# A change to a kernel

A Trainium2 kernel in Tile for eight cores. Each change is traced through the code before it is run; then its result is given, and at the end why.

## The inputs

From the reference program:

~~~python
kernel_name = 'mk_adaln_d1_jaxref_r4_a8c630'
_drawn_inputs = setup_float32
def setup_float32(seed: int=0):
    np.random.seed(seed)
    _w = jnp.asarray
    def _L0_attn_setup():
        import jax, jax.numpy as jnp
        import numpy as np
        B, S, DIM = (2, 512, 256)
        H, DH = (16, 64)
        WIN = 128
        key = jax.random.key(0)
        k1, k2, k3 = jax.random.split(key, 3)
        x = jax.random.normal(k1, (B, S, DIM), dtype=jnp.float32)
        Wqkv = jax.random.normal(k2, (DIM, 3 * H * DH), dtype=jnp.float32) * DIM ** (-0.5)
        Wout = jax.random.normal(k3, (H * DH, DIM), dtype=jnp.float32) * (H * DH) ** (-0.5)
        return {'x': x, 'Wqkv': Wqkv, 'Wout': Wout}
    _L0_attn_in = _L0_attn_setup()
    def _L0_ffn_setup():
        import math
        import jax, jax.numpy as jnp
        import numpy as np
        B, L, D, FF, E, K = (4, 512, 256, 1024, 8, 2)
        CAPACITY_FACTOR = 1.25
        T = B * L
        CAP = math.ceil(CAPACITY_FACTOR * T * K / E)
        key = jax.random.key(0)
        ks = jax.random.split(key, 7)
        return {'h': jax.random.normal(ks[0], (B, L, D), dtype=jnp.float32), 'gate_w': 0.02 * jax.random.normal(ks[1], (E, D), dtype=jnp.float32), 'gate_b': jnp.zeros((E,), dtype=jnp.float32), 'W1': 0.02 * jax.random.normal(ks[2], (E, D, FF), dtype=jnp.float32), 'b1': jnp.zeros((E, FF), dtype=jnp.float32), 'W2': 0.02 * jax.random.normal(ks[3], (E, FF, D), dtype=jnp.float32), 'b2': jnp.zeros((E, D), dtype=jnp.float32)}
    _L0_ffn_in = _L0_ffn_setup()
    _L0_c = _w((lambda *s: np.random.randn(*s).astype(np.float32) * 0.05)(2, 256))
    _L0_wmod = _w((lambda *s: np.random.randn(*s).astype(np.float32) * 0.05)(256, 6 * 256) * 256 ** (-0.5))
    _d = {'L0_attn_x': _L0_attn_in['x'], 'L0_attn_Wqkv': _L0_attn_in['Wqkv'], 'L0_attn_Wout': _L0_attn_in['Wout'], 'L0_ffn_gate_w': _L0_ffn_in['gate_w'], 'L0_ffn_gate_b': _L0_ffn_in['gate_b'], 'L0_ffn_W1': _L0_ffn_in['W1'], 'L0_ffn_b1': _L0_ffn_in['b1'], 'L0_ffn_W2': _L0_ffn_in['W2'], 'L0_ffn_b2': _L0_ffn_in['b2'], 'L0_c': _L0_c, 'L0_wmod': _L0_wmod}
    _x0 = _d['L0_attn_x']
    _d['L0_attn_x'] = jax.random.normal(jax.random.fold_in(jax.random.key(0), 1), (2, 2048, 256), dtype=_x0.dtype)
    del _x0
    return _d
def setup_float32(seed=0):
    import zlib
    import numpy as np
    out = dict(_drawn_inputs(seed))
    spreads = {'L0_ffn_gate_b': (0.0, 0.8), 'L0_ffn_b1': (0.0, 0.8), 'L0_ffn_b2': (0.0, 0.8)}
    factors = {'L0_ffn_gate_w': 5.811, 'L0_ffn_W1': 7.522, 'L0_ffn_W2': 6.024}
    for name, (base, spread) in spreads.items():
        noise = np.random.default_rng([zlib.crc32(name.encode()), seed]).standard_normal(out[name].shape)
        drawn = base * np.exp(spread * noise) if base else spread * noise
        out[name] = jnp.asarray(drawn.astype(out[name].dtype))
    for name, factor in factors.items():
        out[name] = (out[name] * factor).astype(out[name].dtype)
    return out
def setup_inputs():
    return {k: jnp.asarray(v).astype(jnp.bfloat16) for k, v in setup_float32(0).items()}
~~~

## The kernel

This version passes the check below. Parts that the changes do not touch are left out, as marked.

~~~python
import concourse.bass as bass
import concourse.tile as tile
from concourse import mybir
BF = mybir.dt.bfloat16
HF = mybir.dt.float16
F32 = mybir.dt.float32
U32 = mybir.dt.uint32
I32 = mybir.dt.int32
ACTF = mybir.ActivationFunctionType
ALU = mybir.AluOpType
AX = mybir.AxisListType
ENG = mybir.EngineType
# ... lines 13 to 18 left out
def kernel(tc, ins, outs):
# ... lines 20 to 28 left out
    with tc.sbuf_pool(name="const", bufs=1) as cp, tc.sbuf_pool(name="work", bufs=2) as wp, \
            tc.psum_pool(name="ps", bufs=1) as pp:
        bufs = {"s": 4, "a": 3, "acc": 1}
        def psum(tag, shape, dt, name):
            return pp.tile(shape, dt, name=name, tag=tag, bufs=bufs[tag])
        nc.scalar.preload_act_table_set("natural_log_exp_and_others")
        x_sb = cp.tile([128, 5, 256], BF, name="x_sb")
        hs = ((q_s * 4 + 15) % 16) * 128
        x_mine = lambda i: x[0, bass.ds(q_s * 512 + i * 256, 256), :].rearrange("(n p) d -> p n d", p=128)
        nc.sync.dma_start(out=x_sb[:, 1:3, :], in_=x_mine(0))
        nc.sync.dma_start(out=x_sb[:, 0, :], in_=x[0, bass.ds(hs, 128), :])
        nc.sync.dma_start(out=x_sb[:, 3:5, :], in_=x_mine(1))
        cT = cp.tile([128, 2], BF, name="cT")
        nc.scalar.dma_start(out=cT[:], in_=c[0, :].rearrange("(k p) -> p k", p=128))
        wmod_sb = cp.tile([128, 2, 1536], BF, name="wmod_sb")
        wmod_r = wmod[:, :].rearrange("(k p) e -> p k e", p=128)
        nc.scalar.dma_start(out=wmod_sb[:, :, 0:512], in_=wmod_r[:, :, 0:512])
# ... lines 46 to 49 left out
        nc.sync.dma_start(out=wmod_sb[:, :, 512:1536], in_=wmod_r[:, :, 512:1536])
        wout_sb = cp.tile([128, 8, 256], BF, name="wout_sb")
        nc.sync.dma_start(out=wout_sb[:], in_=Wout[:, :].rearrange("(k p) e -> p k e", p=128))
# ... lines 53 to 55 left out
        nc.sync.dma_start(out=gbias[:], in_=gate_b[:].rearrange("(o e) -> o e", o=1).to_broadcast([128, 8]))
        b1n = cp.tile([128, 128], BF, name="b1n")
        nc.sync.dma_start(out=b1n[0:64, :], in_=b1[:, :].rearrange("e (f p) -> (e f) p", p=128))
        b2n = cp.tile([8, 256], BF, name="b2n")
        nc.sync.dma_start(out=b2n[:], in_=b2[:, :])
        w1_sb = cp.tile([128, 8, 2, 1024], BF, name="w1_sb")
        w2_sb = cp.tile([128, 8, 8, 256], BF, name="w2_sb")
# ... lines 63 to 70 stand in the diff
        def warm(n):
            for i in range(n):
                nc.tensor.matmul(wps_[:], lhsT=wz[:, 0:128], rhs=wz[:], start=True, stop=True)
        warm(6)
        pid_v = nc.vector.partition_id()
        ones_f = cp.tile([128, 128], F32, name="ones_f")
        nc.gpsimd.memset(ones_f[:], 1.0)
        ident = cp.tile([128, 128], F32, name="ident")
        nc.gpsimd.affine_select(out=ident[:], in_=ones_f[:], compare_op=ALU.is_equal, fill=0.0, base=0,
# ... lines 80 to 83 left out
        nc.gpsimd.affine_select(out=tri_b[:], in_=ones_b[:], compare_op=ALU.is_ge, fill=0.0, base=0,
# ... lines 85 to 96 left out
        flag = cp.tile([128, 1], F32, name="flag")
        nc.vector.tensor_copy(flag[:], ptab[:, bass.ds(pid_v, 1)])
# ... lines 99 to 105 left out
        nc.vector.tensor_scalar(out=fmask[:], in0=flag[:], scalar1=-1.0, scalar2=1e30, op0=ALU.add, op1=ALU.mult)
# ... lines 107 to 110 left out
        eps_t = cp.tile([128, 1], F32, name="eps_t")
        nc.vector.memset(eps_t[:], 1e-5)
# ... lines 113 to 117 left out
        nc.scalar.activation(out=ce[:], in_=cT[:], func=ACTF.Exp, scale=-1.0)
        nc.vector.tensor_scalar(out=ce[:], in0=ce[:], scalar1=1.0, scalar2=None, op0=ALU.add)
        nc.vector.reciprocal(out=ce[:], in_=ce[:])
        sc = cp.tile([128, 2], F32, name="sc")
        nc.vector.tensor_tensor(out=sc[:], in0=cT[:], in1=ce[:], op=ALU.mult)
        scB = cp.tile([128, 2, 128], BF, name="scB")
        nc.vector.tensor_copy(scB[:], sc[:].unsqueeze(2).to_broadcast([128, 2, 128]))
        modT = cp.tile([128, 6, 2], F32, name="modT")
        def mod_cols(m0, m1):
            modp = psum("a", [128, 512], F32, "modp")
            for m in range(m0, m1):
                for k in range(2):
                    nc.tensor.matmul(modp[:, m:m + 1], lhsT=wmod_sb[:, k, m * 128:(m + 1) * 128], rhs=scB[:, k, 0:1],
                                     start=(k == 0), stop=(k == 1))
            nc.vector.tensor_copy(modT[:].rearrange("p a b -> p (a b)")[:, m0:m1], modp[:, m0:m1])
# ... lines 133 to 199 stand in the diff
        nc.gpsimd.memset(v_sb[:, :, :, 64:65], 1.0)
        nc.gpsimd.tensor_scalar(out=v_sb[:, 0, :, 64:65], in0=v_sb[:, 0, :, 64:65], scalar1=flag[:, 0:1], scalar2=None,
                                op0=ALU.mult)
        def v_half(j, hf):
            ps = psum("a", [128, 512], F32, "vps")
# ... lines 205 to 218 stand in the diff
            for k in range(2):
                nc.tensor.matmul(ps[:, 0:256], lhsT=wqkv_sb[:, k, p * 128:(p + 1) * 128], rhs=hT[:, k, 128 + q0:384 + q0],
                                 start=(k == 0), stop=(k == 1))
            nc.scalar.copy(out=qT[:, p, q0:q0 + 256], in_=ps[:, 0:256])
            k0, k1 = (0, 384) if hf == 0 else (384, 640)
            ps = psum("a", [128, 512], F32, "kps")
            for k in range(2):
                nc.tensor.matmul(ps[:, 0:k1 - k0], lhsT=wqkv_sb[:, k, 1024 + p * 128:1024 + (p + 1) * 128], rhs=hT[:, k, k0:k1],
                                 start=(k == 0), stop=(k == 1))
            nc.vector.tensor_copy(kT[:, p, k0:k1], ps[:, 0:k1 - k0])
        rec_all = cp.tile([128, 2, 8, 2, 2], F32, name="rec_all")
        def attn_scores(hf, p):
            pss = [psum("s", [128, 512], F32, "sps%d" % h) for h in range(2)]
            for (j, i0, i1, s0) in ((0, 0, 1, 0), (1, 0, 2, 1), (2, 1, 2, 3)):
                for h in range(2):
                    r = slice(h * 64, h * 64 + 64)
                    nc.tensor.matmul(pss[h][:, s0 * 128:(s0 + i1 - i0) * 128],
                                     lhsT=kT[r, p, (2 * hf + j) * 128:(2 * hf + j + 1) * 128],
                                     rhs=qT[r, p, (2 * hf + i0) * 128:(2 * hf + i1) * 128], start=True, stop=True)
            pt = wp.tile([128, 2, 2, 2, 128], HF, name="pt", bufs=4)
            for h in range(2):
                nc.scalar.activation(out=pt[:, h].rearrange("p b c d -> p (b c d)"), in_=pss[h][:], func=ACTF.Exp, scale=0.125)
            for b in range(2):
                sgn = 1 if b == 0 else -1
                nc.gpsimd.affine_select(out=pt[:, :, :, b, :], in_=pt[:, :, :, b, :], compare_op=ALU.is_ge, fill=0.0,
# ... lines 244 to 246 left out
        def attn_av(hf, p, pt):
            ops = psum("a", [128, 2, 2, 65], F32, "ops")
# ... lines 249 to 253 left out
            rec = rec_all[:, hf, p].unsqueeze(3)
            nc.vector.reciprocal(out=rec, in_=ops[:, :, :, 64:65])
            o = wp.tile([128, 2, 128], HF, name="o", bufs=4)
            nc.vector.tensor_tensor(out=o[:].rearrange("q i (h d) -> q i h d", d=64),
                                    in0=ops[:, :, :, 0:64], in1=rec.to_broadcast([128, 2, 2, 64]), op=ALU.mult)
            return o
        def attn_tr(hf, p, o):
            tp = psum("a", [128, 256], HF, "otp")
# ... lines 262 to 271 stand in the diff
                nc.tensor.matmul(acc[:, i, :], lhsT=oT[:, i * 128:(i + 1) * 128], rhs=woutg[:, p, :],
                                 start=(p == 0 and i == 0), stop=(p == 7 and i == 1), skip_group_check=True)
        def sums_in_range(hf):
            rec = rec_all[:, hf].rearrange("p a b c -> p (a b c)")
            cl = wp.tile([128, 32], F32, name="cl", bufs=1)
            nc.vector.tensor_scalar(out=cl[:], in0=rec, scalar1=1.0 / 32768.0, scalar2=64.0, op0=ALU.max, op1=ALU.min)
            eq = wp.tile([128, 32], F32, name="eq", bufs=1)
            nc.vector.tensor_tensor(out=eq[:], in0=cl[:], in1=rec, op=ALU.is_equal)
            yield
            ps = psum("a", [1, 32], F32, "okp")
            nc.tensor.matmul(ps[:], lhsT=one_c[:], rhs=eq[:], start=True, stop=True)
            yield
            ok = wp.tile([1, 1], I32, name="ok")
            nc.vector.tensor_reduce(out=ok[:], in_=ps[:], op=ALU.min, axis=AX.X)
            yield
            yield nc.values_load_multi_w_load_instructions(ok[0:1, 0:1], min_val=0, max_val=128,
                                                           skip_runtime_bounds_check_because="a count of 128 rows")[1][0]
        def attend_safe(hf, acc):
            bank, bank2 = [psum("s", [128, 512], F32, "bank%d" % i) for i in range(2)]
            ss = wp.tile([128, 512], F32, name="ss", tag="ohw", bufs=1)
            ptt = wp.tile([128, 512], HF, name="ptt", tag="ohw2", bufs=1)
            o = wp.tile([128, 2, 128], F32, name="so", tag="yb", bufs=1)
            col = wp.tile([128, 4], F32, name="col", bufs=1)
            mx, rc = col[:, 0:2], col[:, 2:4]
            nc.tensor.matmul(acc[:].rearrange("p a b -> p (a b)"), lhsT=wz[:, 0:128], rhs=wz[:], start=True, stop=True)
            qp = wp.tile([128, 256], HF, name="qp", tag="hm0", bufs=2)
            kp = wp.tile([128, 384], HF, name="kp", tag="hm2", bufs=2)
            vp = wp.tile([128, 3, 130], HF, name="vp", tag="hm4", bufs=2)
            wo = wp.tile([128, 256], HF, name="wo", tag="hm6", bufs=2)
            with tc.For_i(0, 8) as p:
# ... lines 302 to 304 left out
                nc.vector.tensor_copy(wo[:], woutg[:, bass.ds(p, 1), :].rearrange("p o d -> p (o d)"))
                for i in range(2):
# ... lines 307 to 314 left out
                    if kb == 0:
                        nc.vector.tensor_scalar(out=s3[:, :, 0:128], in0=s3[:, :, 0:128], scalar1=fmask[:, 0:1], scalar2=None, op0=ALU.add)
                    for base, sgn in ((-1, 1), (128, -1)):
                        nc.gpsimd.affine_select(out=s3, in_=s3, compare_op=ALU.is_ge, fill=-1e30, base=base,
                                                pattern=[[0, 2], [sgn, 256]], channel_multiplier=-sgn)
                    nc.vector.tensor_reduce(out=mx, in_=s3, op=ALU.max, axis=AX.X)
                    nc.vector.tensor_scalar(out=mx, in0=mx, scalar1=-0.125, scalar2=None, op0=ALU.mult)
                    for h in range(2):
                        nc.scalar.activation(out=s3[:, h, :], in_=s3[:, h, :], func=ACTF.Exp, scale=0.125, bias=mx[:, h:h + 1])
# ... lines 324 to 331 left out
                    nc.vector.reciprocal(out=rc.unsqueeze(2), in_=av[:, :, 64:65])
                    nc.vector.tensor_tensor(out=o[:, i, :].rearrange("p (h d) -> p h d", h=2), in0=av[:, :, 0:64],
                                            in1=rc.unsqueeze(2).to_broadcast([128, 2, 64]), op=ALU.mult)
# ... lines 335 to 337 left out
                for i in range(2):
                    nc.tensor.matmul(acc[:, i, :], lhsT=ptt[:, i * 128:(i + 1) * 128], rhs=wo[:],
                                     start=False, stop=True, skip_group_check=True)
        gwm = cp.tile([128, 2, 8], F32, name="gwm")
        cstB = cp.tile([128, 8], F32, name="cstB")
        b1f = cp.tile([128, 8, 8], F32, name="b1f")
        b2g = cp.tile([8, 256], BF, name="b2g")
# ... lines 345 to 378 stand in the diff
        lg = cp.tile([128, 4, 8], F32, name="lg")
        def post(hf, acc):
            bl = slice(2 * hf, 2 * hf + 2)
            nc.vector.tensor_tensor(out=x1[:, bl, :], in0=acc[:], in1=x_sb[:, 1 + 2 * hf:3 + 2 * hf, :], op=ALU.add)
            yield
            st = wp.tile([128, 2, 6], F32, name="st")
            mv = wp.tile([128, 2, 2], F32, name="mv")
# ... lines 386 to 391 left out
            rs2 = wp.tile([128, 2], F32, name="rs2")
            nc.scalar.activation(out=rs2[:], in_=mv[:, :, 1], func=ACTF.Ln, bias=eps_t[:, 0:1])
            yield
            nc.scalar.activation(out=rs2[:], in_=rs2[:], func=ACTF.Exp, scale=-0.5)
            yield
            yield
            for i in range(2):
                nc.vector.tensor_scalar(out=h2n[:, 2 * hf + i, :], in0=x1[:, 2 * hf + i, :], scalar1=mv[:, i, 0:1],
                                        scalar2=rs2[:, i:i + 1], op0=ALU.subtract, op1=ALU.mult)
                yield
            hm_ = wp.tile([128, 2, 256], F32, name="hmod", bufs=1)
            nc.gpsimd.tensor_tensor(out=hm_[:], in0=h2n[:, bl, :], in1=cbR[:].unsqueeze(1).to_broadcast([128, 2, 256]), op=ALU.mult)
            nc.gpsimd.tensor_tensor(out=h2b[:, bl, :], in0=hm_[:], in1=sbR[:].unsqueeze(1).to_broadcast([128, 2, 256]), op=ALU.add)
            yield
            tq = psum("a", [128, 512], F32, "tq")
# ... lines 407 to 410 left out
            h2T = wp.tile([128, 512], F32, name="h2T", bufs=1)
            nc.scalar.copy(out=h2T[:], in_=tq[:])
# ... lines 413 to 415 left out
            lp = psum("a", [128, 512], F32, "lp")
# ... lines 417 to 422 left out
            nc.vector.tensor_tensor(out=lg[:, bl, :], in0=lp[:, 0:16].rearrange("p (i e) -> p i e", i=2),
                                    in1=cstB[:].unsqueeze(1).to_broadcast([128, 2, 8]), op=ALU.add)
# ... lines 425 to 432 left out
        def routing(hf):
# ... lines 434 to 440 left out
            nc.vector.tensor_tensor(out=oh[:, bl, 0:2, :], in0=ix[:, bl, 0:2].unsqueeze(3).to_broadcast([128, 2, 2, 8]),
                                    in1=iota8[:].unsqueeze(1).unsqueeze(1).to_broadcast([128, 2, 2, 8]), op=ALU.is_equal)
            yield
            nc.vector.tensor_tensor(out=oh[:, bl, 2, :], in0=oh[:, bl, 0, :], in1=oh[:, bl, 1, :], op=ALU.add)
            yield
            yield
            ps = psum("a", [128, 512], F32, "cps")
# ... lines 448 to 460 left out
            inc = wp.tile([128, 8], F32, name="inc")
            nc.vector.tensor_tensor_scan(out=inc[:], data0=n_e, data1=zero8[:], initial=0.0, op0=ALU.add, op1=ALU.add)
# ... lines 463 to 466 left out
            sl = wp.tile([128, 2, 8], F32, name="sl")
            nc.vector.tensor_tensor(out=sl[:], in0=cc[:, 0:2, 16:24], in1=inc[:].unsqueeze(1).to_broadcast([128, 2, 8]), op=ALU.add)
            yield
            sl2 = wp.tile([128, 2, 2, 8], F32, name="sl2")
            nc.vector.tensor_tensor(out=sl2[:], in0=sl[:].unsqueeze(2).to_broadcast([128, 2, 2, 8]), in1=oh[:, bl, 0:2, :], op=ALU.mult)
            yield
            nc.vector.tensor_reduce(out=slot[:, bl, :], in_=sl2[:], op=ALU.add, axis=AX.X)
            yield
        def probs():
            ex = wp.tile([128, 4, 8], F32, name="ex", bufs=1)
            nc.vector.tensor_tensor(out=ex[:], in0=m8[:], in1=m8[:, :, 0:1].to_broadcast([128, 4, 8]), op=ALU.subtract)
            yield
            nc.scalar.activation(out=ex[:], in_=ex[:], func=ACTF.Exp)
            yield
            yield
            se = wp.tile([128, 4, 1], F32, name="se", bufs=1)
            nc.vector.tensor_reduce(out=se[:], in_=ex[:], op=ALU.add, axis=AX.X)
            yield
            nc.vector.reciprocal(out=se[:], in_=se[:])
            yield
            nc.vector.tensor_tensor(out=prb[:], in0=ex[:, :, 0:2], in1=se[:].to_broadcast([128, 4, 2]), op=ALU.mult)
            yield
        ybT = [cp.tile([128, 2, 768], BF, name="ybT%d" % h) for h in range(2)]
        ytiles = []
        engs = {"pe": (nc.tensor, ENG.PE), "act": (nc.scalar, ENG.Activation), "dve": (nc.vector, ENG.DVE)}
# ... lines 492 to 495 left out
        consts = {key: nc.values_load_multi_w_load_instructions(one_i[0:1, :], engines=[et], min_val=1, max_val=256,
                                                                skip_runtime_bounds_check_because=why)[1]
                  for key, (_, et) in engs.items()}
        def y_psum(tag):
            y = psum(tag, [128, 2, 256], F32, "y_" + tag)
            nc.tensor.matmul(y[:].rearrange("p a b -> p (a b)"), lhsT=wz[:, 0:128], rhs=wz[:], start=True, stop=True)
            ytiles.append(y)
        chain = []
        def fill():
            while chain:
                try:
                    next(chain[0])
                    return
                except StopIteration:
                    chain.pop(0)
        class Experts:
# ... lines 512 to 515 left out
            def load(self):
                hf = self.hf
                self.posr = wp.tile([128, 2, 8], F32, name="posr")
                nc.vector.tensor_tensor(out=self.posr[:], in0=cc_[hf][:, 0:2, 16:24], in1=oh[:, 2 * hf:2 * hf + 2, 2, :], op=ALU.mult)
                ld = lambda r, et, lo, hi: nc.values_load_multi_w_load_instructions(
                    nb[hf][0:1, r, :], engines=[et], min_val=lo, max_val=hi, skip_runtime_bounds_check_because=why)[1]
                self.ns = {key: ld(0, engs[key][1], 1, 256) for key in ("dve", "pe", "act")}
                self.base = ld(1, ENG.Activation, 0, 512)
            def pick(self, e):
                for key in ("dve", "pe", "act"):
                    eng = engs[key][0]
                    one, step = consts[key]
                    n = self.ns[key][e]
                    r = (e % 4) * 2
                    self.shp[key, e] = eng.shape_register(r)
                    if key == "act":
                        eng.move_shape([self.shp[key, e]], [[(one, n)]])
                    elif key == "pe":
                        self.shp["pe0", e] = eng.shape_register(r + 1)
                        eng.move_shape([self.shp[key, e], self.shp["pe0", e]], [[(one, n)], [(0, n)]])
                    else:
                        self.shp["dve2", e] = eng.shape_register(r + 1)
                        eng.move_shape([self.shp[key, e], self.shp["dve2", e]], [[(one, n)], [(step, 2), (one, n)]])
                sdve = self.shp["dve", e]
                self.ohe[e] = []
                for i in range(2):
                    o = wp.tile([128, 256], BF, name="ohe%d" % i, bufs=3)
                    nc.vector.tensor_scalar(out=o[:].shape_from_register(sdve), in0=iota1[:].shape_from_register(sdve),
                                            scalar1=self.posr[:, i, e:e + 1], scalar2=None, op0=ALU.is_equal)
                    self.ohe[e].append(o)
            def gather(self, e):
                hf, spe = self.hf, self.shp["pe", e]
                ps = psum("a", [128, 2, 256], F32, "xps")
                ohe = self.ohe.pop(e)
                for k in range(2):
                    for i in range(2):
                        nc.tensor.matmul(ps[:, k, :].shape_from_register(spe), lhsT=h2b[:, 2 * hf + i, k * 128:(k + 1) * 128],
                                         rhs=ohe[i][:].shape_from_register(spe), start=(i == 0), stop=(i == 1))
                xg = wp.tile([128, 2, 256], BF, name="xg", bufs=3)
                s2 = self.shp["dve2", e]
                nc.vector.tensor_copy(xg[:].shape_from_register(s2), ps[:].shape_from_register(s2))
                self.xg[e] = xg
            def mm1(self, e, f0):
# ... lines 559 to 561 left out
                for f in (f0, f0 + 2):
# ... lines 563 to 574 left out
                    if on_act:
                        for j in range(2):
                            nc.scalar.activation(out=m[:, j, :].shape_from_register(sact), in_=o[:, j, :].shape_from_register(sact),
                                                 func=ACTF.Relu, bias=b1f[:, e, f + j:f + j + 1])
                            fill()
                    else:
                        nc.vector.tensor_scalar(out=m[:].shape_from_register(sdve2), in0=o[:].shape_from_register(sdve2),
                                                scalar1=0.0, scalar2=None, op0=ALU.max)
                        fill()
                        fill()
# ... lines 585 to 590 left out
            def store(self, e):
                nc.scalar.copy(out=ybT[self.hf][:, :, bass.ds(self.base[e], 256)], in_=ytiles[e % 2][:])
            def step(self, e):
                if e + 2 < 8:
                    self.pick(e + 2)
                if e + 1 < 8:
                    self.gather(e + 1)
                if e < 8:
                    self.mm1(e, 0)
                if 0 <= e - 2:
                    self.store(e - 2)
                if 0 <= e - 1 < 8:
                    self.mm2(e - 1, 0)
                if e < 8:
                    self.mm1(e, 4)
                if 0 <= e - 1 < 8:
                    self.mm2(e - 1, 1)
            def finish(self):
                self.step(8)
                self.store(7)
        every = cp.tile([128, 8, 16], F32, name="every")
        cw = cp.tile([128, 4, 2], F32, name="cw")
        def exchange_counts():
            cnt2 = cp.tile([128, 16], F32, name="cnt2")
            nc.vector.tensor_tensor(out=cnt2[:], in0=cc_[0][:, 2, 0:16], in1=cc_[1][:, 2, 0:16], op=ALU.add)
            with tc.collective(replica_groups=[list(range(8))], shared_outs=[every[:]], sems=1) as cc:
                (recv,) = cc.sems
                inc = cc.remote_dma_broadcast_einops(every[:], cnt2[:], remote_sem=recv, repeat="R p f -> S p R f")
                cc.wait_inc(recv, inc, acquire=[every[:]])
            yield
        wsum = cp.tile([128, 4, 8], BF, name="wsum")
        def keep_weights():
            base = cp.tile([128, 16], F32, name="base")
            ev2 = cp.tile([128, 16, 8], F32, name="ev2")
            nc.vector.tensor_tensor(out=ev2[:], in0=every[:].rearrange("p r f -> p f r"),
                                    in1=ltm[:].unsqueeze(1).to_broadcast([128, 16, 8]), op=ALU.mult)
            yield
            nc.vector.tensor_reduce(out=base[:], in_=ev2[:], op=ALU.add, axis=AX.X)
            yield
            base1 = cp.tile([128, 16], F32, name="base1")
            nc.vector.tensor_tensor(out=base1[:], in0=base[:], in1=cc_[0][:, 2, 0:16], op=ALU.add)
            pos = cp.tile([128, 4, 16], F32, name="pos")
            for hf, b in ((0, base), (1, base1)):
                nc.vector.tensor_tensor(out=pos[:, 2 * hf:2 * hf + 2, :], in0=cc_[hf][:, 0:2, 0:16],
                                        in1=b[:].unsqueeze(1).to_broadcast([128, 2, 16]), op=ALU.add)
                yield
            nc.vector.scalar_tensor_tensor(out=pos[:], in0=pos[:], scalar=CAP, in1=oh[:, :, 0:2, :].rearrange("p i c e -> p i (c e)"),
                                           op0=ALU.is_le, op1=ALU.mult)
            yield
            nc.vector.tensor_reduce(out=cw[:], in_=pos[:].rearrange("p i (c e) -> p i c e", c=2), op=ALU.add, axis=AX.X)
            yield
            nc.vector.tensor_tensor(out=cw[:], in0=cw[:], in1=prb[:], op=ALU.mult)
            yield
            ws = wp.tile([128, 4, 2, 8], F32, name="ws", bufs=1)
            nc.vector.tensor_tensor(out=ws[:], in0=oh[:, :, 0:2, :], in1=cw[:].unsqueeze(3).to_broadcast([128, 4, 2, 8]), op=ALU.mult)
            yield
            nc.vector.tensor_tensor(out=wsum[:], in0=ws[:, :, 0, :], in1=ws[:, :, 1, :], op=ALU.add)
# ... lines 648 to 650 left out
        def weights(hf):
            ohs = wp.tile([128, 2, 512], BF, name="ohw", bufs=1)
            oht = wp.tile([128, 2, 512], BF, name="ohw2", bufs=1)
            for i in range(2):
                b = 2 * hf + i
                nc.vector.tensor_scalar(out=ohs[:, i, :], in0=iotaS[:], scalar1=slot[:, b, 0:1], scalar2=cw[:, b, 0:1], op0=ALU.is_equal, op1=ALU.mult)
                yield
                nc.vector.tensor_scalar(out=oht[:, i, :], in0=iotaS[:], scalar1=slot[:, b, 1:2], scalar2=cw[:, b, 1:2], op0=ALU.is_equal, op1=ALU.mult)
                yield
                nc.vector.tensor_tensor(out=ohs[:, i, :], in0=ohs[:, i, :], in1=oht[:, i, :], op=ALU.add)
                yield
            yield
            for j in range(2):
                wps = psum("a", [128, 2, 256], BF, "wps")
# ... lines 665 to 670 left out
                nc.scalar.copy(out=ohT[hf][:, 2 * j:2 * j + 2, :], in_=wps[:])
                yield
            wps = psum("a", [8, 256], BF, "wps8")
# ... lines 674 to 680 left out
        def combine(hf):
            yb = wp.tile([128, 4, 256], BF, name="yb", bufs=1)
            for j in range(2):
                yt = psum("a", [128, 2, 256], BF, "ytp")
                for s in range(2):
                    for k in range(2):
                        q = 2 * j + s
                        nc.tensor.transpose(yt[:, s, k * 128:(k + 1) * 128], ybT[hf][:, k, q * 128:(q + 1) * 128], ident_b[:])
                yield
                nc.vector.tensor_tensor(out=yb[:, 2 * j:2 * j + 2, :], in0=yt[:], in1=gb_b[:].unsqueeze(1).to_broadcast([128, 2, 256]), op=ALU.mult)
                yield
            yield
            for i in range(2):
                ps = psum("a", [128, 256], F32, "fps")
                nc.tensor.matmul(ps[:], lhsT=wsT[hf][:, i * 128:(i + 1) * 128], rhs=b2g[:], start=True, stop=False)
                for s in range(4):
                    nc.tensor.matmul(ps[:], lhsT=ohT[hf][:, s, i * 128:(i + 1) * 128], rhs=yb[:, s, :], start=False, stop=(s == 3))
                yield
                yield
                nc.vector.tensor_tensor(out=res[hf][:, i, :], in0=ps[:], in1=x1[:, 2 * hf + i, :], op=ALU.add)
                yield
        of = out[:, :, :].rearrange("b s d -> (b s) d").rearrange("(r i p) d -> p r i d", r=8, p=128)
        def send(hf):
            fin = cp.tile([128, 8, 512], BF, name="fin%d" % hf, tag="wqkv_sb" if hf == 0 else "kq")
            with tc.collective(replica_groups=[list(range(8))], shared_outs=[fin[:]], sems=1) as cc:
                (recv,) = cc.sems
                inc = cc.remote_dma_broadcast_einops(fin[:], res[hf][:].rearrange("p i d -> p (i d)"), remote_sem=recv, repeat="R p f -> S p R f")
                cc.wait_inc(recv, inc, acquire=[fin[:]])
            for i in range(2):
# ... lines 710 to 728 stand in the diff
            u = t - 4
            if 0 <= u < N:
                hf, p = seq[u]
# ... lines 732 to 818 stand in the diff
~~~

## The check

Each version is built for the chip and then run in the instruction-level simulator with its race detector on. The run must end, and the outputs must be finite and agree with the reference within bounds. A version can fail by a data race, a semaphore race, a deadlock, NaN or inf, wrong values, a read of memory that it has not written, or a refusal by the build. The simulator fills memory that was never written with NaN and refuses most reads of bytes that still belong to an earlier tile. Tile gives a tile its slot at its first write; tiles of one tag take their slots in the order in which the code first writes them, while other ready work may be reordered; a deadlock over slots is found when the kernel is built.

## Change 1, to the kernel above

~~~diff
--- before.py
+++ after.py
@@ -63,8 +63,8 @@
         for e in range(8):
             nc.sync.dma_start(out=w1_sb[:, e], in_=W1[e].rearrange("(k p) f -> p k f", p=128))
             nc.sync.dma_start(out=w2_sb[:, e], in_=W2[e].rearrange("(k p) d -> p k d", p=128))
-        start = tc.manual_schedule(engines={ENG.PE, ENG.DVE, ENG.Activation})
-        start.__enter__()
+        order = tc.manual_schedule(engines={ENG.PE, ENG.DVE, ENG.Activation})
+        order.__enter__()
         wz = cp.tile([128, 512], BF, name="wz")
         nc.vector.memset(wz[:], 0.0)
         wps_ = psum("s", [128, 512], F32, "warm")
@@ -133,67 +133,75 @@
         sa, sb = modT[:, 0, :], modT[:, 3, :]
         ca1 = cp.tile([128, 2], F32, name="ca1")
         cb1 = cp.tile([128, 2], F32, name="cb1")
-        def gate(out_, in_, shape, name):
-            sg = wp.tile(shape, F32, name="sg" + name, bufs=1)
-            nc.vector.tensor_scalar(out=sg[:], in0=in_, scalar1=0.0, scalar2=None, op0=ALU.is_ge)
-            nc.vector.tensor_scalar(out=sg[:], in0=sg[:], scalar1=2.0, scalar2=-1.0, op0=ALU.mult, op1=ALU.add)
-            ab = wp.tile(shape, F32, name="ab" + name, bufs=1)
-            nc.vector.tensor_tensor(out=ab[:], in0=in_, in1=sg[:], op=ALU.mult)
-            nc.vector.tensor_scalar(out=ab[:], in0=ab[:], scalar1=0.25, scalar2=None, op0=ALU.max)
-            nc.vector.tensor_tensor(out=out_, in0=ab[:], in1=sg[:], op=ALU.mult)
-        def rows_gate(gi, name):
+        def rows_gate(gi, g):
             gp = psum("a", [128, 512], F32, "gp")
             for k in range(2):
                 nc.tensor.matmul(gp[:, 0:256], lhsT=scB[:, k, :], rhs=wmod_sb[:, k, gi * 256:(gi + 1) * 256],
                                  start=(k == 0), stop=(k == 1))
-            g = cp.tile([128, 256], F32, name=name)
-            gate(g[:], gp[:, 0:256], [128, 256], "r")
-            return g
-        def rstd(var_ap, n, tag):
-            rs = wp.tile([128, n], F32, name="rs", tag=tag)
-            nc.scalar.activation(out=rs[:], in_=var_ap, func=ACTF.Ln, bias=eps_t[:, 0:1])
-            nc.scalar.activation(out=rs[:], in_=rs[:], func=ACTF.Exp, scale=-0.5)
-            return rs
+            yield
+            sg = wp.tile([128, 256], F32, name="sg", bufs=1)
+            nc.vector.tensor_scalar(out=sg[:], in0=gp[:, 0:256], scalar1=0.0, scalar2=2.0, op0=ALU.is_ge, op1=ALU.mult)
+            yield
+            mag = wp.tile([128, 256], F32, name="mag", bufs=1)
+            nc.vector.scalar_tensor_tensor(out=mag[:], in0=sg[:], scalar=-1.0, in1=gp[:, 0:256], op0=ALU.add, op1=ALU.mult)
+            yield
+            nc.vector.tensor_scalar(out=mag[:], in0=mag[:], scalar1=0.25, scalar2=None, op0=ALU.max)
+            yield
+            nc.vector.scalar_tensor_tensor(out=g[:], in0=sg[:], scalar=-1.0, in1=mag[:], op0=ALU.add, op1=ALU.mult)
+            yield
         st1 = cp.tile([128, 5, 6], F32, name="st1")
         mv1 = cp.tile([128, 5, 2], F32, name="mv1")
         h_n = cp.tile([128, 5, 256], HF, name="h_n")
         hT = cp.tile([128, 2, 640], HF, name="hT")
         def ln1(blocks, between=lambda: None):
             n = len(blocks)
+            lo, hi = min(blocks), max(blocks) + 1
             for i in blocks:
                 nc.vector.bn_stats(out=st1[:, i, :], in_=x_sb[:, i, :])
-            lo, hi = min(blocks), max(blocks) + 1
+                yield
             for i in blocks:
                 nc.vector.bn_aggr(out=mv1[:, i, :], in_=st1[:, i, :])
-            rs1 = rstd(mv1[:, lo:hi, 1], n, "rs1%d" % lo)
+            yield
+            rs1 = wp.tile([128, n], F32, name="rs1%d" % lo)
+            nc.scalar.activation(out=rs1[:], in_=mv1[:, lo:hi, 1], func=ACTF.Ln, bias=eps_t[:, 0:1])
+            yield
+            nc.scalar.activation(out=rs1[:], in_=rs1[:], func=ACTF.Exp, scale=-0.5)
             between()
+            yield
             nmr = wp.tile([128, 1], F32, name="nmr")
             last = blocks[-1]
             nc.vector.scalar_tensor_tensor(out=nmr[:], in0=mv1[:, last, 0:1], scalar=-1.0, in1=rs1[:, last - lo:last - lo + 1],
                                            op0=ALU.mult, op1=ALU.mult)
-            nc.scalar.activation(out=h_n[:, last, :], in_=x_sb[:, last, :], func=ACTF.Identity, scale=rs1[:, last - lo:last - lo + 1],
-                                 bias=nmr[:, 0:1])
             for i in blocks[:-1]:
                 nc.vector.tensor_scalar(out=h_n[:, i, :], in0=x_sb[:, i, :], scalar1=mv1[:, i, 0:1], scalar2=rs1[:, i - lo:i - lo + 1],
                                         op0=ALU.subtract, op1=ALU.mult)
-        def ln1_tr(blocks):
-            i0, i1 = min(blocks), max(blocks) + 1
+            yield
+            nc.scalar.activation(out=h_n[:, last, :], in_=x_sb[:, last, :], func=ACTF.Identity, scale=rs1[:, last - lo:last - lo + 1],
+                                 bias=nmr[:, 0:1])
+            yield
+            yield
+            i0, i1 = lo, hi
             for k in range(2):
                 tp = psum("a", [128, 512], HF, "tp")
                 for i in blocks:
                     nc.tensor.transpose(tp[:, (i - i0) * 128:(i - i0 + 1) * 128], h_n[:, i, k * 128:(k + 1) * 128], ident_h[:])
                 dst, src = hT[:, k, i0 * 128:i1 * 128], tp[:, 0:(i1 - i0) * 128]
+                yield
                 if k == 0:
                     nc.scalar.activation(out=dst, in_=src, func=ACTF.Identity, scale=ca1[:, k:k + 1], bias=sa[:, k:k + 1])
                 else:
                     nc.vector.tensor_scalar(out=dst, in0=src, scalar1=ca1[:, k:k + 1], scalar2=sa[:, k:k + 1],
                                             op0=ALU.mult, op1=ALU.add)
+                yield
         def first_mod():
             mod_cols(0, 4)
             nc.vector.tensor_scalar(out=ca1[:], in0=modT[:, 1, :], scalar1=1.0, scalar2=None, op0=ALU.add)
             warm(5)
-        ln1((1, 2, 0), first_mod)
-        ln1_tr((1, 2, 0))
+        def emit(g, n=1000):
+            for _ in range(n):
+                if next(g, "end") == "end":
+                    return
+        emit(ln1((1, 2, 0), first_mod))
         qT = cp.tile([128, 8, 512], HF, name="qT", tag="kq")
         kT = cp.tile([128, 8, 640], HF, name="kT")
         v_sb = cp.tile([128, 5, 16, 65], HF, name="v_sb")
@@ -205,14 +213,18 @@
             for k in range(2):
                 nc.tensor.matmul(ps[:], lhsT=hT[:, k, j * 128:(j + 1) * 128],
                                  rhs=wqkv_sb[:, k, 2048 + hf * 512:2048 + (hf + 1) * 512], start=(k == 0), stop=(k == 1))
+            yield
             dst = v_sb[:, j, hf * 8:hf * 8 + 8, 0:64]
             src = ps[:].rearrange("p (h d) -> p h d", d=64)
-            if j == 0:
+            if j == 0 and hf == 0:
                 nc.vector.tensor_scalar(out=dst, in0=src, scalar1=flag[:, 0:1], scalar2=None, op0=ALU.mult)
+            elif j == 0:
+                nc.scalar.activation(out=dst, in_=src, func=ACTF.Identity, scale=flag[:, 0:1])
             elif hf == 0:
                 nc.vector.tensor_copy(dst, src)
             else:
                 nc.scalar.copy(out=dst, in_=src)
+            yield
         def qk_pair(hf, p):
             q0 = 256 * hf
             ps = psum("a", [128, 512], F32, "qps")
@@ -262,10 +274,7 @@
             for i in range(2):
                 nc.tensor.transpose(tp[:, i * 128:(i + 1) * 128], o[:, i, :], ident_h[:])
             oT = wp.tile([128, 256], HF, name="oT", bufs=4)
-            if p % 2 == 0:
-                nc.scalar.copy(out=oT[:], in_=tp[:])
-            else:
-                nc.vector.tensor_copy(oT[:], tp[:])
+            nc.vector.tensor_copy(oT[:], tp[:])
             return oT
         def attn_proj(p, oT, acc):
             for i in range(2):
@@ -345,34 +354,53 @@
         woutg = cp.tile([128, 8, 256], HF, name="woutg")
         cbR = cp.tile([128, 256], F32, name="cbR")
         sbR = cp.tile([128, 256], F32, name="sbR")
+        ga_b = cp.tile([128, 256], F32, name="ga_b")
+        gb_b = cp.tile([128, 256], F32, name="gb_b")
+        def prep_ga():
+            mod_cols(4, 12)
+            yield
+            nc.vector.tensor_scalar(out=cb1[:], in0=modT[:, 4, :], scalar1=1.0, scalar2=None, op0=ALU.add)
+            yield
+            yield from rows_gate(2, ga_b)
+            for p in range(8):
+                nc.gpsimd.tensor_tensor(out=woutg[:, p, :], in0=wout_sb[:, p, :], in1=ga_b[:], op=ALU.mult)
+                yield
         def prep_rows():
-            gp = psum("a", [128, 512], F32, "gp")
-            for j, gi in enumerate((4, 3)):
+            for gi, dst in ((4, cbR), (3, sbR)):
+                gp = psum("a", [128, 512], F32, "gp")
                 for k in range(2):
-                    nc.tensor.matmul(gp[:, j * 256:j * 256 + 256], lhsT=scB[:, k, :], rhs=wmod_sb[:, k, gi * 256:(gi + 1) * 256],
+                    nc.tensor.matmul(gp[:, 0:256], lhsT=scB[:, k, :], rhs=wmod_sb[:, k, gi * 256:(gi + 1) * 256],
                                      start=(k == 0), stop=(k == 1))
-            nc.vector.tensor_scalar(out=cbR[:], in0=gp[:, 0:256], scalar1=1.0, scalar2=None, op0=ALU.add)
-            nc.vector.tensor_copy(sbR[:], gp[:, 256:512])
-            gb = rows_gate(5, "gb_b")
-            nc.vector.tensor_tensor(out=b2g[:], in0=b2n[:], in1=gb[0:8, :], op=ALU.mult)
-            return gb
+                yield
+                nc.vector.tensor_scalar(out=dst[:], in0=gp[:, 0:256], scalar1=(1.0 if gi == 4 else 0.0), scalar2=None, op0=ALU.add)
+                yield
+            yield from rows_gate(5, gb_b)
+            nc.vector.tensor_tensor(out=b2g[:], in0=b2n[:], in1=gb_b[0:8, :], op=ALU.mult)
+            yield
         def prep_gate():
             ps = psum("a", [128, 512], BF, "gwp")
             gwTf = wp.tile([128, 2, 8], F32, name="gwTf", bufs=1)
             sbB = wp.tile([128, 2, 128], F32, name="sbB", bufs=1)
             for k in range(2):
                 nc.tensor.transpose(ps[:, k * 8:(k + 1) * 8], gw8[:, k * 128:(k + 1) * 128], ident_b[0:8, 0:8])
+            yield
             nc.vector.tensor_copy(gwTf[:].rearrange("p a b -> p (a b)"), ps[:, 0:16])
+            yield
             for k in range(2):
                 nc.vector.tensor_scalar(out=gwm[:, k, :], in0=gwTf[:, k, :], scalar1=cb1[:, k:k + 1], scalar2=None, op0=ALU.mult)
             nc.vector.tensor_copy(sbB[:], sb.unsqueeze(2).to_broadcast([128, 2, 128]))
+            yield
+            yield
             ps2 = psum("a", [128, 512], F32, "cstp")
             for k in range(2):
                 nc.tensor.matmul(ps2[:, 0:8], lhsT=sbB[:, k, :], rhs=gwTf[:, k, :], start=(k == 0), stop=(k == 1))
+            yield
             nc.vector.tensor_tensor(out=cstB[:], in0=ps2[:, 0:8], in1=gbias[:], op=ALU.add)
             ps3 = psum("a", [128, 512], BF, "bp")
             nc.tensor.transpose(ps3[:, 0:128], b1n[:], ident_b[:])
+            yield
             nc.vector.tensor_copy(b1f[:].rearrange("p a b -> p (a b)"), ps3[:, 0:64])
+            yield
         x1 = cp.tile([128, 4, 256], F32, name="x1")
         h2n = cp.tile([128, 4, 256], F32, name="h2n")
         h2b = cp.tile([128, 4, 256], BF, name="h2b")
@@ -710,19 +738,24 @@
                 nc.sync.dma_start(out=of[:, :, 2 * hf + i, :], in_=fin[:, :, i * 256:(i + 1) * 256])
         for j in (1, 2, 0):
             for h in range(2):
-                v_half(j, h)
-        start.__exit__(None, None, None)
+                emit(v_half(j, h))
         seq = [(hf, p) for hf in range(2) for p in range(8)]
         pts, os_, oTs, accs = {}, {}, {}, {}
         N = len(seq)
-        def at(t):
+        def at(t, n):
+            def rest():
+                for _ in range(n):
+                    fill()
             if t + 1 < N:
                 qk_pair(*seq[t + 1])
+                rest()
             if t < N:
                 pts[t] = attn_scores(*seq[t])
+                rest()
             u = t - 2
             if 0 <= u < N:
                 os_[u] = attn_av(*seq[u], pts.pop(u))
+                rest()
             u = t - 3
             if 0 <= u < N:
                 oTs[u] = attn_tr(*seq[u], os_.pop(u))
@@ -732,87 +765,66 @@
                 if p == 0:
                     accs[hf] = psum("acc", [128, 2, 256], F32, "acc")
                 attn_proj(p, oTs.pop(u), accs[hf])
+            rest()
         ex0, ex1 = Experts(0), Experts(1)
-        def emit(g, n=1000):
-            for _ in range(n):
-                if next(g, "end") == "end":
-                    return
-        with tc.manual_schedule(engines={ENG.PE}):
-            qk_pair(0, 0)
-            for t in range(16):
-                if t == 1:
-                    mod_cols(4, 12)
-                    nc.vector.tensor_scalar(out=cb1[:], in0=modT[:, 4, :], scalar1=1.0, scalar2=None, op0=ALU.add)
-                    ga_b = rows_gate(2, "ga_b")
-                    for q in range(2):
-                        nc.gpsimd.tensor_tensor(out=woutg[:, 4 * q:4 * q + 4, :], in0=wout_sb[:, 4 * q:4 * q + 4, :],
-                                                in1=ga_b[:].unsqueeze(1).to_broadcast([128, 4, 256]), op=ALU.mult)
-                if t == 2:
-                    prep_gate()
-                    gb_b = prep_rows()
-                if t == 3:
-                    ln1((3, 4))
-                    ln1_tr((3, 4))
-                if 4 <= t < 8:
-                    v_half(3 + (t - 4) // 2, t % 2)
-                if t == 14:
-                    emit(p0, 4)
-                if t == 15:
-                    emit(p0)
-                at(t)
-                if t == 9:
-                    g0 = sums_in_range(0)
-                    emit(g0, 2)
-                if t == 10:
-                    emit(g0, 1)
-                    ok0 = next(g0)
-                if t == 11:
-                    with tc.If(ok0 < 128, preferred_fallthrough_block=True):
-                        attend_safe(0, accs[0])
-                    p0 = post(0, accs[0])
-                    emit(p0, 9)
-        p0 = routing(0)
-        with tc.manual_schedule(engines={ENG.PE, ENG.DVE, ENG.Activation}):
-            emit(p0, 5)
-            at(16)
-            emit(p0)
-            at(17)
-            g1 = sums_in_range(1)
-            emit(g1, 1)
-            ex0.load()
-            ex0.pick(0)
-            ex0.pick(1)
-            ex0.gather(0)
-            y_psum("a")
-            at(18)
-            emit(g1, 2)
-            ok1 = next(g1)
-            ex0.pick(2)
-            ex0.gather(1)
-            ex0.mm1(0, 0)
-            at(19)
-            with tc.If(ok1 < 128, preferred_fallthrough_block=True):
-                attend_safe(1, accs[1])
-            chain.extend([post(1, accs[1]), routing(1), probs(), exchange_counts()])
-            ex0.mm1(0, 4)
-            y_psum("acc")
-            for e in range(1, 8):
-                ex0.step(e)
-            while chain:
-                fill()
-            ex1.load()
-            ex1.pick(0)
-            ex0.step(8)
-            ex1.pick(1)
-            ex1.gather(0)
-            ex0.store(7)
-            chain.extend([keep_weights(), weights(0), weights(1), combine(0)])
-            for e in range(8):
-                ex1.step(e)
-                if e == 6:
-                    while chain:
-                        fill()
-                    send(0)
-            ex1.finish()
-            emit(combine(1))
+        qk_pair(0, 0)
+        chain.extend([prep_ga(), ln1((3, 4)), v_half(3, 0), v_half(3, 1), prep_rows(), v_half(4, 0), v_half(4, 1), prep_gate()])
+        for t in range(12):
+            at(t, 1 if t < 10 else 2)
+            if t == 9:
+                g0 = sums_in_range(0)
+                emit(g0, 2)
+            if t == 10:
+                emit(g0, 1)
+                ok0 = next(g0)
+        while chain:
+            fill()
+        with tc.If(ok0 < 128, preferred_fallthrough_block=True):
+            attend_safe(0, accs[0])
+        chain.extend([post(0, accs[0]), routing(0)])
+        for t in range(12, 16):
+            at(t, 2)
+        at(16, 3)
+        while chain:
+            fill()
+        ex0.load()
+        at(17, 0)
+        g1 = sums_in_range(1)
+        emit(g1, 1)
+        ex0.pick(0)
+        ex0.pick(1)
+        ex0.gather(0)
+        y_psum("a")
+        at(18, 0)
+        emit(g1, 2)
+        ok1 = next(g1)
+        ex0.pick(2)
+        ex0.gather(1)
+        ex0.mm1(0, 0)
+        at(19, 0)
+        with tc.If(ok1 < 128, preferred_fallthrough_block=True):
+            attend_safe(1, accs[1])
+        chain.extend([post(1, accs[1]), routing(1), probs(), exchange_counts()])
+        ex0.mm1(0, 4)
+        y_psum("acc")
+        for e in range(1, 8):
+            ex0.step(e)
+        while chain:
+            fill()
+        ex1.load()
+        ex1.pick(0)
+        ex0.step(8)
+        ex1.pick(1)
+        ex1.gather(0)
+        ex0.store(7)
+        chain.extend([keep_weights(), weights(0), weights(1), combine(0)])
+        for e in range(8):
+            ex1.step(e)
+            if e == 6:
+                while chain:
+                    fill()
+                send(0)
+        ex1.finish()
+        emit(combine(1))
         send(1)
+        order.__exit__(None, None, None)
~~~

### Trace

1. The diff, hunk by hunk.
   - `start` becomes `order`: one manual schedule over PE, DVE and Activation, closed after `send(1)`.
   - `gate`, `rstd` and `ln1_tr` are gone. `rows_gate` and `ln1` become generators (SBUF tags `sg`, `mag`, `rs1%d`, `nmr`; PSUM tag `a`). `ln1` writes `h_n` and then `hT`.
   - `emit` moves up, and `emit(ln1((1, 2, 0), first_mod))` runs to its end.
   - `v_half` becomes a generator; its (j=0, hf=1) copy moves to ScalarE.
   - The `oT` copy is always on VectorE.
   - `prep_ga`, `prep_rows` and `prep_gate` are generators writing `modT`, `cb1`, `woutg`, `cbR`, `sbR`, `ga_b`, `gb_b`, `b2g`, `gwm`, `cstB` and `b1f`.
   - `at(t, n)` calls `rest()` between its parts, and each call does `n` fills.
   - The main loop puts the preparation into `chain`, drained by these fills.

2. New operands. `rows_gate` computes (2·[gp≥0] − 1)·gp, which is |gp|, then takes the maximum with 0.25 and multiplies by the sign. That is the old result. Each `scalar_tensor_tensor` takes at most one tensor from PSUM, `gp`, as the Trainium skill's PSUM page requires of a VectorE instruction. The GpSimd multiply for `woutg` reads SBUF only. The new `v_half` ScalarE form reads PSUM with the SBUF scale `flag[:, 0:1]`. All of these are legal.

3. Can a chain tile that holds an `a` slot over a yield block PE? `gp` in `rows_gate` is read in the two steps after its write. If it is written in the fill after `attn_av`, then `otp`, `qps` and `kps` are first written before the second read. That is three tiles beside `gp` with three slots. The `oT` copy that frees `otp` stands before `kps` in program order, so `kps` can take that slot. The language description has slots come from a free pool, and `y_psum("a")` already holds one `a` slot through the whole expert phase while others turn over. No cycle is found here.

4. With the whole program in code order, each preparation must be emitted before its first reader. That needs a fill count. `fill` advances `chain[0]` by one yield and returns. On StopIteration it pops and goes straight on to the next generator, so an ending generator costs no fill.
   Fills per `at` with n=1 are: one after `qk_pair`, one after `attn_scores`, one after `attn_av` when `0 <= u < N`, and one at the end. So `at(0)` gives 3 (total 3) and `at(1)` gives 3 (6), since u = −2 and −1 skip `attn_av`. `at(2)` gives 4 (10), `at(3)` 4 (14), `at(4)` 4 (18), `at(5)` 4 (22), `at(6)` 4 (26). `at(7)` begins with 26 done.

5. Steps of `prep_ga`: 1 is `mod_cols(4, 12)`, 2 is `cb1`, 3 the `gp` matmuls, 4 `sg`, 5 `mag`, 6 the maximum, 7 `ga_b`, and 8 to 15 are `woutg[:, p, :]` for p = 0 to 7.
   First reader: `attn_proj(0, ...)` in `at(4)`, after 14 + 3 = 17 fills. All eight slices are written by 15, so this read is covered. `cb1`, from step 2, is written long before `prep_gate`.

6. Steps of `ln1((3, 4))`, beginning with fill 16, in which `prep_ga` ends:
   - 16 and 17: `bn_stats` for blocks 3 and 4, with the `yield` inside the loop.
   - 18: both `bn_aggr`.
   - 19: Ln.
   - 20: Exp and the empty `between()`.
   - 21: `nmr` and `h_n` block 3.
   - 22: `h_n` block 4 through Identity.
   - 23: the second bare `yield`.
   - 24: the k=0 transposes.
   - 25: `hT[:, 0, 384:640]` through ScalarE.
   - 26: the k=1 transposes.
   - 27: `hT[:, 1, 384:640]` through VectorE.
   
   Does a reader come before fill 27? `at(7)` opens with `if t + 1 < N: qk_pair(*seq[t + 1])`, and `seq[8]` is (1, 0). In `qk_pair(1, 0)`, q0 = 256, so `rhs=hT[:, k, 128 + q0:384 + q0]` is columns 384 to 640. The key part has `k0, k1 = (384, 640)`, the same columns. Both loops run k = 0 and k = 1. Fill 27 is the `rest()` after this call. So k=1 is read with 26 fills done, one step before its write.

7. Could something else have written those bytes? The first `ln1((1, 2, 0))` has lo = 0 and hi = 3, so it writes columns 0 to 384 only. `hT` is allocated once in `cp` with no shared tag. The step order is plain in the printed code: `fill`, `at`, `qk_pair`, `ln1` and `prep_ga` are all shown. The omitted lines 244 to 246 and 249 to 253 lie in `attn_scores` and `attn_av`; what they hold is not seen, but the printed counting has no fill there. A dependency tracker cannot order a read after a write that the code issues later: it makes the VectorE write wait for the read instead. With that wait, the matmuls are not moved behind it.

8. Did the removed code have this order? It ran `ln1((3, 4))` and `ln1_tr((3, 4))` whole at `t == 3`, before `at(3)`, four trips before `qk_pair(1, 0)`. So the early read is new.

9. The `v_sb` readers. Steps 28 to 31 are `v_half(3, 0)` and `v_half(3, 1)`. Steps 32 to 41 are `prep_rows`: 32 to 35 for `cbR` and `sbR`, 36 to 40 for `rows_gate`, 41 for `b2g`. Step 42 is the `v_half(4, 0)` matmul and 43 its copy into `v_sb`.
   Fills are 30 after `at(7)`, 34 after `at(8)` and 38 after `at(9)`. `at(10)` has n=2: 40 after `qk_pair`, 42 after the scores, then `attn_av(1, 0)`. Its key blocks for hf=1 should be 2, 3 and 4, by the `2 * hf + j` of `attn_scores`; the indexing lines of `attn_av` are left out. If so, block 4 is read before fill 43 writes it. This is a second miss by one step.

10. The remainder. `prep_gate` completes in `at(11)`, before the `while chain: fill()` after the loop and before `post(0)` reads `cbR`, `sbR` and `cstB`. `rec_all` for hf=0 is complete at `at(9)`, when u=7, before `sums_in_range(0)`. `attn_proj` for p=7 is in `at(11)`, before the `If`. The chain is drained before `ex0.load()`, so routing(0) is issued by then. Nothing earlier fails here.

11. Weighing. The first fault is certain on every schedule: PE reads `hT[:, 1, 384:640]` in `qk_pair(1, 0)` before any instruction has written those columns. It is not a race, because the later write is ordered after the read. It is not a deadlock, because the read waits on nothing. The bytes are unwritten, so they hold the simulator's NaN, which would pass into `qT` and `kT` for that pair. The read itself comes first, so the forecast is a read of never-written memory, with NaN as the other form in which the same fault could be reported. The `v_sb` miss in step 9 comes later.

Verdict before the run: it reads memory that it has not written, or goes out of bounds (chance of passing: 4 in 100).

### Result

The version read memory that it had not written, or went out of bounds.

~~~text
concourse.bass_interp.WorkerFailure: Worker process crashed during simulation: 1 (exit code 1), 2 (exit code 1), 3 (exit code 1), 4 (exit code 1), 5 (exit code 1), 6 (exit code 1), 7 (exit code 1), 8 (exit code 1)
Worker 1 raised RuntimeError: Attempt to read data for sbuf tensor hT_218 (id: 44) accessed memory that's uninitialized
(The other workers' errors are in this exception's `raised`, and on stderr.)
~~~

## Trying a fix

Step 6 found it: `hT_218` is the `hT` whose k=1 columns 384 to 640 `qk_pair(1, 0)` reads after 26 fills, one before fill 27. Step 9 likely adds block 4 of `v_sb`. Two fills per `rest()` in `at(0)` advance both, which reordering `chain` alone cannot.

~~~diff
--- before.py
+++ after.py
@@ -771,5 +771,5 @@
         chain.extend([prep_ga(), ln1((3, 4)), v_half(3, 0), v_half(3, 1), prep_rows(), v_half(4, 0), v_half(4, 1), prep_gate()])
         for t in range(12):
-            at(t, 1 if t < 10 else 2)
+            at(t, 1 if 0 < t < 10 else 2)
             if t == 9:
                 g0 = sums_in_range(0)
~~~

`at(0)` now gives 6 fills, so 29 stand before `at(7)` and step 27 is covered. In `at(10)` the count is 45 before `attn_av`, past step 43. At most a chain tile, `okp` and one tile of `at` hold the three `a` slots, so a deadlock is unlikely. The remaining risk is a second fault that the early stop hid, such as one in the left-out lines. Chance of passing: 84 in 100.

The patched version passed the check.

The run confirms that three more fills in `at(0)` remove the early read and bring no slot deadlock; the patched version was not run on a chip. It does not test the `v_sb` miss apart, which rested on left-out lines of `attn_av`. The patch cures the fault: writes now precede reads, by two steps at both places. It gives up the single fill per `rest()` in `at(0)`, and no other printed place needs mending.

## Why change 1 failed

The rule follows from dependencies being recorded as the code emits instructions: emission order decides, and no dependency can make a read wait for a later write. Before the change, `ln1((3, 4))` and `ln1_tr((3, 4))` stood whole at `t == 3`, ahead of the pair that reads them. A chip (not run) would multiply leftover SBUF bytes into `qT` and `kT`, so it would be harmed too.

The trace in hindsight. The forecast was right. Steps 4 to 6 decided it, and recounted, they hold. The message settles the doubt left in step 11 between an unwritten read and NaN.

Step 9 rested on left-out lines of `attn_av`. Its count holds, but no run shows that fault, since the first stops the failing version. The patched version has that copy emitted before `attn_av(1, 0)`. Step 3 rested on conditional reasoning about free slots; no build message reports a slot deadlock, and the patched version passed.

To carry over. When straight-line preparation is cut into generator steps fed by a fixed number of fills per trip, count, for each read, the yields up to the last write of the bytes it reads and compare with the fills done before that read, as for `hT` before `qk_pair(1, 0)`.
